# A change to a kernel

A Trainium2 kernel in raw Bass. Each change is traced through the code before it is run; then its result is given, and at the end why.

## The inputs

From the reference program:

~~~python
kernel_name = 'mk_gnn_preln_d1_gnn_r8_49c34e'
_drawn_inputs = setup_inputs
def setup_inputs(seed: int=0):
    np.random.seed(seed)
    _w = jnp.asarray
    def _rec_inputs():
        import jax
        import jax.numpy as jnp
        _gk = jax.random.key(seed)
        x = -0.000202 + 1 * jax.random.normal(jax.random.fold_in(_gk, 1), (12500, 128), jnp.float32)
        _s = jax.random.randint(jax.random.fold_in(_gk, 2), (200000,), 0, 12500, jnp.int32)
        _d = jax.random.randint(jax.random.fold_in(_gk, 3), (200000,), 0, 12500, jnp.int32)
        _loop = jnp.arange(12500, dtype=jnp.int32)
        src = jnp.concatenate([_s, _d, _loop])
        dst = jnp.concatenate([_d, _s, _loop])
        _o = jnp.argsort(dst, stable=True)
        src = src[_o]
        dst = dst[_o]
        edge_attr_64 = 0.000155561 + 1.00019 * jax.random.normal(jax.random.fold_in(_gk, 11), (412500, 64), jnp.float32)
        return (x, src, dst, edge_attr_64)
    x, src, dst, edge_attr_64 = _rec_inputs()
    def _L0_gnn_setup():
        import jax, jax.numpy as jnp
        import numpy as np
        N_NODES, N_EDGES = (6250, 75000)
        NODE_DIM, EDGE_DIM = (128, 64)
        H, HD = (4, 32)
        key = jax.random.key(seed)
        k = jax.random.split(key, 6)
        node_features = jax.random.normal(k[0], (N_NODES, NODE_DIM), jnp.float32)
        edge_indices = jax.random.randint(k[1], (2, N_EDGES), 0, N_NODES, jnp.int32)
        edge_features = jax.random.normal(k[2], (N_EDGES, EDGE_DIM), jnp.float32)
        W_node = jax.random.normal(k[3], (H * HD, NODE_DIM), jnp.float32) / np.sqrt(NODE_DIM).astype(np.float32)
        W_edge = jax.random.normal(k[4], (H * HD, EDGE_DIM), jnp.float32) / np.sqrt(EDGE_DIM).astype(np.float32)
        a = jax.random.normal(k[5], (H, 3 * HD), jnp.float32)
        return {'node_features': node_features, 'edge_indices': edge_indices, 'edge_features': edge_features, 'W_node': W_node, 'W_edge': W_edge, 'a': a}
    _L0_gnn_all = _L0_gnn_setup()
    _L0_gnn_in = {k: v for k, v in _L0_gnn_all.items() if k in ('W_node', 'W_edge', 'a')}
    del _L0_gnn_all
    return {'x': x, 'src': src, 'dst': dst, 'edge_attr_64': edge_attr_64, 'L0_gnn_W_node': _L0_gnn_in['W_node'], 'L0_gnn_W_edge': _L0_gnn_in['W_edge'], 'L0_gnn_a': _L0_gnn_in['a']}
def setup_inputs(seed=0):
    import zlib
    import numpy as np
    out = dict(_drawn_inputs(seed))
    spreads = {}
    factors = {}
    for name, (base, spread) in spreads.items():
        noise = np.random.default_rng([zlib.crc32(name.encode()), seed]).standard_normal(out[name].shape)
        drawn = base * np.exp(spread * noise) if base else spread * noise
        out[name] = jnp.asarray(drawn.astype(out[name].dtype))
    for name, factor in factors.items():
        out[name] = (out[name] * factor).astype(out[name].dtype)
    return out
~~~

## The kernel

This version passes the check below. Parts that the changes do not touch are left out, as marked.

~~~python
import concourse.bass as bass
from concourse import mybir
from contextlib import ExitStack
P = 128
N = 12500
E = 412500
D = 128
H = 4
HD = 32
K = 64
W = 98
NP = P * W
T = 3224
KB = 13
BLOCKS = T // KB
PAIRS2 = BLOCKS // 2
SLOTS = 4
HB = HD + 1
VAL = H * HB
ROW = VAL + H
COL = KB + 1
CL = 512
CE = P * T // CL
SENTINEL = 16000
BIG = 2.0 ** 126
EPS = 1e-5
NG = 7
STEPS = W // NG
UN = 8
ITERS = BLOCKS // UN
RING = 8
PIECES = 8
PT = T // PIECES
COUNTS = (0, 2, 4, 7, 12, 20, 29, 38, 47, 56, 65, 74, 83, 92, 99)
Q = 32
GW = P + Q
def graph_attention_kernel(nc, x, x_t, src, dstf, dst16, lasts, ends, first, ea, w_node, w_node_t, a_blk, we2,
                           ident_c, centre_c, cols_c, out):
    fp32, bf16, i32, i16 = mybir.dt.float32, mybir.dt.bfloat16, mybir.dt.int32, mybir.dt.int16
    ALU = mybir.AluOpType
    ACT = mybir.ActivationFunctionType
    ds = bass.ds
    rows = nc.dram_tensor("rows_scratch", [NP, ROW], fp32).ap()
    tnode_d = nc.dram_tensor("tnode_scratch", [NP, H], fp32).ap()
    rest_d = nc.dram_tensor("rest_scratch", [NP, 1], fp32).ap()
    tdst_d = nc.dram_tensor("tdst_scratch", [P * T + NP, H], fp32).ap()
    state_d = nc.dram_tensor("state_scratch", [P * T + 1, ROW], fp32).ap()
    ctx = ExitStack()
    with ctx:
        def sb(name, shape, dt):
            return ctx.enter_context(nc.sbuf_tensor(name, shape, dt))
        def ps(name, cols):
            return ctx.enter_context(nc.psum_tensor(name, [P, cols], fp32))
        def sem(name):
            return ctx.enter_context(nc.semaphore(name))
        big = sb("big", [P, T * H], fp32)
        td = big[:, :].rearrange("p (t h) -> p t h", h=H)
        hT = big[:, 0:NP]
        xr = big[:, 0:NP].rearrange("p (w d) -> p w d", d=D)
        idx = sb("idx", [P, 2, SLOTS * KB], i32)
        slots = sb("slots", [P, SLOTS * KB, ROW], fp32)
        V = sb("V", [P, 2, ROW * COL], fp32)
        R = sb("R", [P, 2, KB, ROW], fp32)
        eab = sb("eab", [P, 2, KB * P], fp32)
        pen = sb("pen", [P, BLOCKS, H, COL], bf16)
        pen_a = sb("pen_a", [P, T], bf16)
        att = sb("att", [P, H * COL], fp32)
        z = sb("z", [P, H * KB], fp32)
        z2 = sb("z2", [P, H * KB], fp32)
        dm = sb("dm", [P, H * KB], fp32)
        D1 = sb("D1", [P, 2, H * KB], fp32)
        D2 = sb("D2", [P, 2, H * COL], fp32)
        w_att = sb("w_att", [P, 4 * GW], fp32)
        ae_t = sb("ae_t", [P, KB * Q], fp32)
# ... lines 75 to 109 left out
        assert UN % (2 * SLOTS) == 0 and BLOCKS % UN == 0 and T % PIECES == 0
# ... lines 111 to 122 left out
        A = ps("A", 2048)
        ps_ae = [ps("ae0", 512), ps("ae1", 512)]
        ps_w = ps("wexp", 512)
        ps_x = ps("extra", 512)
        a_all = A[:, 0:VAL * COL]
        w_exp = [ps_w[:, 0:H * KB], ps_x[:, 0:H * KB]]
        var_p = [ps_x[:, 0:W // 2], ps_w[:, 0:W // 2]]
        centred = [A[:, k * 1024:k * 1024 + NG * P] for k in range(2)]
        WE = D + 2 * H
# ... lines 132 to 147 left out
        idx_dma = [sem(f"idx_dma{k}") for k in range(2)]
        ea_dma = [sem(f"ea_dma{k}") for k in range(2)]
        gather_dma = [sem(f"gather_dma{k}") for k in range(SLOTS)]
        store_dma = [sem(f"store_dma{k}") for k in range(2)]
        ae_done, ae_taken, d_ready, w_ready, a_ready, val_done, scanned, copied = (
            sem("ae_done"), sem("ae_taken"), sem("d_ready"), sem("w_ready"), sem("a_ready"), sem("val_done"),
            sem("scanned"), sem("copied"))
# ... lines 155 to 161 left out
        block = ctx.enter_context(nc.Block())
        def after(eng, s, v):
            if not (isinstance(v, int) and v <= 0):
                eng.wait_ge(s, v)
        def loop(eng, body):
            for q in range(UN):
                body(0, q)
            with eng.Fori(1, ITERS) as it:
                for q in range(UN):
                    body(it, q)
        EB = ITERS * UN
        hk = lambda a: a.rearrange("p (h t) -> p h t", h=H)
        vcols = lambda k: V[:, k, :].rearrange("p (c t) -> p c t", t=COL)
        mcols = lambda k: V[:, k, VAL * COL:ROW * COL]
        def tail_views():
            f = {}
            o = 0
            def take(n, parts=P):
                nonlocal o
                a = v_tail[0:parts, o:o + n]
                o += n
                return a
            f["pk"], f["pm"] = take(VAL), take(VAL)
            f["pw"], f["mk"] = take(P), take(P)
            f["mf"], f["e1"], f["e2"], f["sf"] = take(P + 1), take(P), take(P), take(P + 1)
            f["nm"] = take(P)
            assert o <= ROW * COL
            r0 = R[:, 0, :, :].rearrange("p a b -> p (a b)")
            q = 0
            def more(n, parts=P):
                nonlocal q
                a = r0[0:parts, q:q + n]
                q += n
                return a
            f["mf4"], f["g1"], f["g2"], f["sf4"] = more(P + 1, H), more(P, H), more(P, H), more(P + 1, H)
            f["cf"] = more(ROW)
            f["fx"] = more(3 * H)
            f["em"] = [more(NG * H).rearrange("p (w h) -> p w h", h=H) for _ in range(2)]
            f["tmp"] = more(VAL)
            f["den"] = more(H)
            f["dg"] = more(NG * H)
            assert q <= KB * ROW
            return f
        @block.sync
        def _(sp):
# ... lines 207 to 211 left out
            for g in range(STEPS):
                sp.dma_start(hT[:, g * NG * P:(g + 1) * NG * P], x_t[:, g * NG * P:(g + 1) * NG * P]).then_inc(loaded_x[g], 16)
            sp.dma_start(dst_s, dstf).then_inc(loaded_dst, 16)
            sp.dma_start(ends_s[:, :], ends).then_inc(loaded_ends, 16)
            sp.dma_start(first_i[:, :], first).then_inc(loaded_ends, 16)
# ... lines 217 to 219 left out
            sp.dma_start(idx[:, 0, :], src[:, 0:SLOTS * KB]).then_inc(idx_dma[0], 16)
# ... lines 221 to 224 left out
            for g in range(STEPS):
                sp.wait_ge(rows_ready, g + 1)
                sp.dma_start(rows.rearrange("(p w) r -> p w r", p=P)[:, g * NG:(g + 1) * NG, :], row_t[g % 2]).then_inc(rows_stored[g % 2], 16)
                if g == 6:
                    sp.wait_ge(tdst_filled, 64)
# ... lines 230 to 239 left out
            def store(b, k):
                sp.wait_ge(copied, b + 1)
                sp.dma_start(state_rows[:, ds(b * (KB * ROW), KB * ROW)], R[:, k, :, :].rearrange("p t r -> p (t r)")).then_inc(store_dma[k], 16)
            def body(it, q):
                i = it * UN + q
                if q % SLOTS == 0:
                    j = it * 2 + q // SLOTS
                    after(sp, gather_dma[SLOTS - 1], j * (16 * KB))
                    sp.dma_start(idx[:, 1 - q // SLOTS, :], src[:, ds(j * (SLOTS * KB) + SLOTS * KB, SLOTS * KB)]).then_inc(idx_dma[1 - q // SLOTS], 16)
                if q % 2 == 0:
                    d = it * (UN // 2) + q // 2
                    sp.wait_ge(ae_done, d + 1)
                    sp.dma_start(eab[:, q // 2 % 2, :], ea[ds(d * P + 2 * P, P), :]).then_inc(ea_dma[q // 2 % 2], 16)
                store(i, q % 2)
            loop(sp, body)
            sp.wait_ge(d_ready, EB)
            for k in range(2):
                sp.wait_ge(store_dma[k], 16 * (BLOCKS // 2))
# ... lines 258 to 267 left out
        def _(pool):
            def gather(buf, table, index, done):
                pool.indirect_dma_start(buf, None, table, bass.IndirectOffsetOnAxis(ap=index, axis=0)).then_inc(done, 16)
            def scatter(table, index, buf, done):
                pool.indirect_dma_start(table, bass.IndirectOffsetOnAxis(ap=index, axis=0), buf, None).then_inc(done, 16)
# ... lines 273 to 283 left out
            for g in range(STEPS):
                pool.wait_ge(put_ready, 1 if g < STEPS - 1 else 2)
                pool.wait_ge(rows_ready, g + 1)
                for n in range(NG):
                    k = g * NG + n
                    scatter(tdst_d[:, :], put_i[:, k:k + 1], tnode[:, k, :], scattered)
            pool.wait_ge(loaded_ends, 32)
            pool.wait_ge(tnode_stored, 16)
            gather(t_first[:, :], tnode_d[:, :], first_i[:, 0:1], first_dma)
            for k in range(2):
                pool.wait_ge(rows_stored[k], 16 * (STEPS // 2))
            def body(it, q):
                s = q % SLOTS
                if s == 0:
                    pool.wait_ge(idx_dma[q // SLOTS], it * 16 + 16)
                after(pool, val_done, it * UN + q - SLOTS + 1)
                pool.sem_inc(slots_taken, 1)
                for j in range(KB):
                    gather(slots[:, s * KB + j, :], rows[:, :], idx[:, q // SLOTS, s * KB + j:s * KB + j + 1], gather_dma[s])
            loop(pool, body)
            pool.wait_ge(rest_stored, 16)
            gather(x_first[:, :], x[:, :], first_i[:, 0:1], first_dma)
            gather(rest_first[:, :], rest_d[:, :], first_i[:, 0:1], first_dma)
            pool.wait_ge(flags_done, 1)
            pool.wait_ge(zero_stored, 16)
            for k in range(2):
                pool.wait_ge(store_dma[k], 16 * (BLOCKS // 2))
            pool.wait_ge(val_done, BLOCKS)
            gather(s_first[:, :], state_d[:, :], fe_i[:, 0:1], fix_gather)
            for g in range(STEPS):
                if g >= 7:
                    pool.wait_ge(group_done, g - 6)
                for n in range(NG):
                    k = g * NG + n
# ... lines 318 to 322 left out
        def _(act):
            act.wait_ge(half_done, 1)
            act.wait_ge(loaded_lasts, 32)
            def count_chunks(m):
                a, b = COUNTS[m], COUNTS[m + 1]
                for k in range(a, b):
                    nc.scalar.activation(junk_a[k % 9], last_b[:, :], ACT.Sign, bias=half_n[:, k:k + 1], scale=-1.0, accum_out=sgn[:, k:k + 1])
                act.drain()
                nc.scalar.activation(chunk_i[:, a:b], sgn[:, a:b], ACT.Copy, bias=CL / 2.0, scale=0.5).then_inc(chunk_ready, 1)
            def copy_weights():
                act.wait_ge(w_done, 1)
                act.wait_ge(consts, 1)
                nc.scalar.copy(w_ext[:, D:D + 2 * H], ps_x[:, 128:128 + 2 * H])
                for j in range(2):
                    last = nc.scalar.copy(w_att[j * K:(j + 1) * K, :].rearrange("p (a c) -> p a c", c=GW)[:, :, j * H:(j + 1) * H],
                                          ps_x[j * K:(j + 1) * K, 256:256 + H].rearrange("p (a c) -> p a c", a=1).broadcast_to([K, 4, H]))
                last.then_inc(w_copied, 1)
            def node_step(g):
                act.wait_ge(centre_done, g + 1)
                after(act, var_done, g - 1)
                nc.scalar.activation(sq[g % 2], centred[g % 2], ACT.Square)
                nc.scalar.activation(hT[:, g * NG * P:(g + 1) * NG * P], centred[g % 2], ACT.Relu).then_inc(squared, 1)
            def deviation(part):
                a, b = part * W // 2, (part + 1) * W // 2
                act.wait_ge(var_copied, part + 1)
                nc.scalar.activation(std[:, a:b], var_s[:, a:b], ACT.Sqrt).then_inc(std_done, 1)
# ... lines 349 to 356 left out
            deviation(1)
            act.wait_ge(pen_a_done, 1)
            act.wait_ge(pen_set, 1)
            for h in range(H):
                last = nc.scalar.activation(pen[:, :, h, 1:COL], pen_a[:, :].rearrange("p (b t) -> p b t", t=KB), ACT.Relu)
            last.then_inc(pen_done, 1)
            def body(it, q):
                i = it * UN + q
                v = q % 2
                act.wait_ge(d_ready, i + 1)
                after(act, val_done, i - 1)
                nc.scalar.activation(w_exp[v], D1[:, v, :], ACT.Exp).then_inc(w_ready, 1)
                after(act, scanned, i)
                nc.scalar.activation(a_all.rearrange("p (h v t) -> p h v t", h=H, v=HB),
                                     D2[:, v, :].rearrange("p (h a t) -> p h a t", h=H, a=1).broadcast_to([P, H, HB, COL]),
                                     ACT.Exp).then_inc(a_ready, 1)
            loop(act, body)
            act.wait_ge(mf_done, 1)
            f = tail_views()
            nc.scalar.activation(f["e1"], f["e1"], ACT.Exp)
            nc.scalar.activation(f["e2"], f["e2"], ACT.Exp)
            nc.scalar.activation(f["g1"], f["g1"], ACT.Exp)
            nc.scalar.activation(f["g2"], f["g2"], ACT.Exp).then_inc(fac_done, 1)
            act.wait_ge(fix_max, 1)
            nc.scalar.activation(f["fx"], f["fx"], ACT.Exp).then_inc(fix_exp, 1)
            for g in range(STEPS):
                act.wait_ge(get_dma[g], 16 * NG)
                after(act, group_done, g - 1)
                k = g * NG % 49
                nc.scalar.activation(f["em"][g % 2], slots[:, k:k + NG, VAL:ROW], ACT.Exp, scale=-1.0).then_inc(em_done, 1)
        @block.vector
        def _(dve):
# ... lines 389 to 393 left out
            nc.vector.memset(att[:, :], 0.0)
# ... lines 395 to 399 left out
            def count_within(k):
                dve.wait_ge(chunk_dma[k % RING], 16 * (k // RING + 1))
                nc.vector.tensor_scalar(junk_v[k % RING], ring[:, k % RING, :], cols[:, k:k + 1], None, ALU.is_lt, ALU.add,
                                        accum_out=within[:, k:k + 1]).then_inc(chunk_used, 1)
            def variance(part):
                a, b = part * W // 2, (part + 1) * W // 2
                dve.wait_ge(var_done, 7 * (part + 1))
                nc.vector.tensor_scalar(var_s[:, a:b], var_p[part], 1.0 / D, EPS, ALU.mult, ALU.add).then_inc(var_copied, 1)
# ... lines 408 to 434 left out
            def inverse_deviation():
                dve.wait_ge(std_done, 2)
                nc.vector.reciprocal(rstd[:, :], std[:, :])
                dve.drain()
                nc.vector.tensor_tensor(std[:, :], rstd[:, :], rstd[:, :], ALU.mult)
                dve.drain()
                nc.vector.tensor_tensor(std[:, :], std[:, :], var_s[:, :], ALU.mult)
                dve.drain()
                nc.vector.tensor_scalar(std[:, :], std[:, :], -0.5, 1.5, ALU.mult, ALU.add)
                dve.drain()
                nc.vector.tensor_tensor(rstd[:, :], rstd[:, :], std[:, :], ALU.mult)
                dve.drain()
            EARLY = W - NG
# ... lines 448 to 470 left out
            positions(EARLY, W, EARLY + 1)
            nc.vector.tensor_scalar(rest[:, :], deg[:, :], -1.0, float(E), ALU.mult, ALU.add).then_inc(rest_ready, 1)
            for g in range(1, STEPS):
                project_copy(g)
# ... lines 475 to 479 left out
            nc.vector.memset(pen[:, :, :, 0:1], -BIG).then_inc(pen_set, 1)
# ... lines 481 to 498 left out
            def targets(k):
                dve.wait_ge(td_dma[k], 16)
                a, b = k * PT, (k + 1) * PT
                if k == 0:
                    dve.wait_ge(first_dma, 16)
                    nc.vector.tensor_copy(td[:, 0, :], t_first[:, :])
                    dve.drain()
                for h in range(H):
                    nc.vector.tensor_tensor_scan(td[:, a:b, h], pen_a[:, a:b], td[:, a:b, h],
                                                 td[:, a - 1, h:h + 1] if k else -BIG, ALU.min, ALU.max)
            def logits(it, q):
                i = it * UN + q
                v = q % 2
                s = q % SLOTS
                if v == 0:
                    dve.wait_ge(ae_done, it * (UN // 2) + q // 2 + 1)
                    nc.vector.transpose(ae_t[:, :], ps_ae[q // 2 % 2][:, 0:KB * Q]).then_inc(ae_taken, 1)
                dve.wait_ge(gather_dma[s], it * (32 * KB) + 16 * KB * (q // SLOTS + 1))
                nc.vector.tensor_tensor(hk(z[:, :]), slots[:, s * KB:(s + 1) * KB, VAL:ROW].rearrange("p t h -> p h t"),
                                        td[:, ds(i * KB, KB), :].rearrange("p t h -> p h t"), ALU.add)
                dve.drain()
                nc.vector.tensor_tensor(hk(z2[:, :]), hk(z[:, :]),
                                        ae_t[:, :].rearrange("p (t c) -> p c t", c=Q)[:, v * H:(v + 1) * H, :], ALU.add)
                dve.drain()
                nc.vector.scalar_tensor_tensor(hk(att[:, :])[:, :, 1:COL], hk(z2[:, :]), 0.2, hk(z2[:, :]), ALU.mult, ALU.max)
                dve.drain()
                nc.vector.tensor_tensor_scan(mcols(v), pen[:, ds(i, 1), :, :].rearrange("p a h t -> p (a h t)"), att[:, :], 0.0, ALU.min, ALU.max)
                dve.drain()
                after(dve, a_ready, i - 1)
                nc.vector.tensor_tensor(hk(D1[:, v, :]), hk(att[:, :])[:, :, 1:COL], hk(mcols(v))[:, :, 1:COL], ALU.subtract)
                nc.vector.tensor_tensor(hk(dm[:, :]), hk(mcols(v))[:, :, 0:KB], hk(mcols(v))[:, :, 1:COL], ALU.subtract)
                nc.vector.tensor_copy(hk(att[:, :])[:, :, 0:1], hk(mcols(v))[:, :, KB:COL])
                dve.drain()
                nc.vector.scalar_tensor_tensor(hk(D2[:, v, :])[:, :, 1:COL], pen[:, ds(i, 1), :, 1:COL].rearrange("p a h t -> p (a h) t"),
                                               -BIG, hk(dm[:, :]), ALU.add, ALU.add)
                dve.drain().then_inc(d_ready, 1)
            def sums(b, k, s, fresh):
                dve.wait_ge(w_ready, b + 1)
                v4 = vcols(k)[:, 0:VAL, :].rearrange("p (h v) t -> p h v t", h=H)
                nc.vector.tensor_tensor(v4[:, :, :, 1:COL],
                                        slots[:, s * KB:(s + 1) * KB, 0:VAL].rearrange("p t (h v) -> p h v t", h=H),
                                        w_exp[k].rearrange("p (h a t) -> p h a t", h=H, a=1).broadcast_to([P, H, HB, KB]),
                                        ALU.mult).then_inc(val_done, 1)
                if fresh:
                    nc.vector.memset(vcols(k)[:, 0:VAL, 0:1], 0.0)
                else:
                    nc.vector.tensor_copy(vcols(k)[:, 0:VAL, 0:1], vcols(1 - k)[:, 0:VAL, KB:COL])
                dve.drain()
                dve.wait_ge(a_ready, b + 1)
                nc.vector.tensor_tensor_scan(V[:, k, 0:VAL * COL], a_all, V[:, k, 0:VAL * COL], 0.0, ALU.mult, ALU.add).then_inc(scanned, 1)
# ... lines 549 to 551 left out
            def body(it, q):
                logits(it, q)
                sums(it * UN + q, q % 2, q % SLOTS, isinstance(it, int) and q == 0)
                dve.drain()
                after(dve, store_dma[q % 2], it * (8 * UN) + 16 * (q // 2))
                nc.vector.tensor_copy(R[:, q % 2, :, :], vcols(q % 2)[:, :, 1:COL].rearrange("p c t -> p t c")).then_inc(copied, 1)
                if isinstance(it, int) and q < PIECES - 1:
                    targets(q + 1)
# ... lines 560 to 562 left out
            endc = vcols(1)[:, :, KB:COL].rearrange("p c a -> p (c a)")
            hv = lambda a: a.rearrange("p (h v) -> p h v", h=H)
            wide = lambda a, n: a.rearrange("p (h b) -> p h b", b=1).broadcast_to([P, H, n])
            nc.vector.tensor_copy(hv(f["pk"][:, 0:D]), hv(endc[:, 0:VAL])[:, :, 0:HD])
            nc.vector.tensor_copy(f["pk"][:, D:VAL].rearrange("p (h b) -> p h b", b=1), hv(endc[:, 0:VAL])[:, :, HD:HB])
            nc.vector.tensor_copy(hv(f["pm"][:, 0:D]), wide(endc[:, VAL:ROW], HD))
            nc.vector.tensor_copy(f["pm"][:, D:VAL], endc[:, VAL:ROW])
            nc.vector.tensor_copy(f["pw"], flag[:, 3:4].broadcast_to([P, P]))
            dve.wait_ge(store_dma[0], 16 * (BLOCKS // 2))
# ... lines 572 to 650 left out
        def _(pe):
# ... lines 652 to 656 left out
            def centring(g):
                pe.wait_ge(loaded_x[g], 16)
                after(pe, squared, g - 1)
                for a, b in ((0, 512), (512, NG * P)):
                    last = mm(centred[g % 2][:, a:b], centre[:, :], hT[:, g * NG * P + a:g * NG * P + b], start=True, stop=True)
                last.then_inc(centre_done, 1)
# ... lines 663 to 672 left out
            for g in range(STEPS):
                after(pe, rows_ready, g)
                for a, b, bank in proj:
                    for n in range(a, b):
                        last = mm(bank[:, (n - a) * WE:(n - a + 1) * WE], hT[:, (g * NG + n) * P:(g * NG + n + 1) * P], w_ext[:, :],
                                  start=True, stop=True)
                last.then_inc(projected, 1)
            pe.wait_ge(rows_ready, STEPS)
            def body(it, q):
                if q % 2 == 0:
                    k = q // 2 % 2
                    pe.wait_ge(ea_dma[k], it * 32 + 16 * (q // 4 + 1))
                    after(pe, ae_taken, it * (UN // 2) + q // 2 - 1)
                    for a in range(4):
                        last = mm(ps_ae[k][:, 0:KB * Q], w_att[:, a * P:(a + 1) * P], eab[:, k, a * KB * Q:(a + 1) * KB * Q],
                                  start=a == 0, stop=a == 3)
                    last.then_inc(ae_done, 1)
            loop(pe, body)
            f = tail_views()
            pe.wait_ge(end_packed, 1)
            tp(ps_ae[0][:, 0:P], f["pk"][:, 0:D], ident[:, :])
            tp(ps_ae[0][:, P:2 * P], f["pm"][:, 0:D], ident[:, :])
# ... lines 695 to 701 left out
def kernel(**inputs):
# ... lines 703 to 707 left out
    src = _np.asarray(inputs["src"])
    dst = _np.asarray(inputs["dst"])
    ea = _np.asarray(inputs["edge_attr_64"])
    w_node = _np.asarray(inputs["L0_gnn_W_node"])
    w_edge = _np.asarray(inputs["L0_gnn_W_edge"])
    att = _np.asarray(inputs["L0_gnn_a"])
    f4 = _np.float32
    xp = _np.zeros((NP, D), f4)
    xp[:N] = x
    xt = xp.reshape(P, W, D).transpose(2, 1, 0).reshape(D, NP)
    srcp = _np.zeros(P * T, _np.int32)
# ... lines 719 to 721 left out
    dst2 = dstp.reshape(P, T)
    dst512 = dstp.reshape(CL, CE)
# ... lines 724 to 728 left out
    eap = _np.zeros((P * T, K), f4)
    eap[:E] = ea
    eat = eap.reshape(4, Q, PAIRS2, 2, KB, K).transpose(2, 3, 5, 0, 4, 1).reshape(PAIRS2 * P, KB * P)
    eat = _np.concatenate([eat, _np.zeros((2 * P, KB * P), f4)])
# ... lines 733 to 740 left out
    given = {
        "x": xp, "x_t": xt, "src": _np.concatenate([srcp.reshape(P, T), _np.zeros((P, SLOTS * KB), _np.int32)], axis=1), "dstf": dst2.astype(f4), "dst16": dst512.astype(_np.int16),
# ... lines 743 to 748 left out
    for name, a in given.items():
        a = _np.ascontiguousarray(a)
        arrays[f"in_{name}_dram"] = a
        args.append(nc.dram_tensor(f"in_{name}_dram", a.shape, _mybir.dt.from_np(a.dtype), kind="ExternalInput").ap())
    args.append(nc.dram_tensor("out_0_dram", (NP + P, D), _mybir.dt.float32, kind="ExternalOutput").ap())
# ... lines 754 to 757 left out
~~~

## The check

Each version is built for the chip and then run in the instruction-level simulator with its race detector on. The run must end, and the outputs must be finite and agree with the reference within bounds. A version can fail by a data race, a semaphore race, a deadlock, NaN or inf, wrong values, a read of memory that it has not written, or a refusal by the build. The simulator fills memory that was never written with NaN and refuses most reads of bytes that still belong to an earlier tile.

## Change 1, to the kernel above

~~~diff
--- before.py
+++ after.py
@@ -13,8 +13,9 @@
 T = 3224
 KB = 13
 BLOCKS = T // KB
-PAIRS2 = BLOCKS // 2
-SLOTS = 4
+PAIRS = BLOCKS // 2
+PB = 2 * KB
+PCOL = PB + 1
 HB = HD + 1
 VAL = H * HB
 ROW = VAL + H
@@ -26,8 +27,8 @@
 EPS = 1e-5
 NG = 7
 STEPS = W // NG
-UN = 8
-ITERS = BLOCKS // UN
+UP = 4
+ITERS = PAIRS // UP
 RING = 8
 PIECES = 8
 PT = T // PIECES
@@ -57,19 +58,23 @@
         td = big[:, :].rearrange("p (t h) -> p t h", h=H)
         hT = big[:, 0:NP]
         xr = big[:, 0:NP].rearrange("p (w d) -> p w d", d=D)
-        idx = sb("idx", [P, 2, SLOTS * KB], i32)
-        slots = sb("slots", [P, SLOTS * KB, ROW], fp32)
-        V = sb("V", [P, 2, ROW * COL], fp32)
-        R = sb("R", [P, 2, KB, ROW], fp32)
+        idx = sb("idx", [P, 2, 2 * PB], i32)
+        slots = sb("slots", [P, 2 * PB, ROW], fp32)
+        V = sb("V", [P, 2, VAL * COL], fp32)
+        R = sb("R", [P, 2, PB, ROW], fp32)
         eab = sb("eab", [P, 2, KB * P], fp32)
-        pen = sb("pen", [P, BLOCKS, H, COL], bf16)
+        pen = sb("pen", [P, PAIRS, H, PCOL], bf16)
+        pen_end = sb("pen_end", [P, 2, H, COL], bf16)
         pen_a = sb("pen_a", [P, T], bf16)
-        att = sb("att", [P, H * COL], fp32)
-        z = sb("z", [P, H * KB], fp32)
-        z2 = sb("z2", [P, H * KB], fp32)
-        dm = sb("dm", [P, H * KB], fp32)
-        D1 = sb("D1", [P, 2, H * KB], fp32)
-        D2 = sb("D2", [P, 2, H * COL], fp32)
+        att = sb("att", [P, H * PCOL], fp32)
+        att_end = sb("att_end", [P, H * COL], fp32)
+        M = sb("M", [P, 2, H * PCOL], fp32)
+        z = sb("z", [P, H * PB], fp32)
+        z2 = sb("z2", [P, H * PB], fp32)
+        dm = sb("dm", [P, H * PB], fp32)
+        D1 = sb("D1", [P, 2, H * PB], fp32)
+        D2 = sb("D2", [P, 2, H * 2 * COL], fp32)
+        D2_end = sb("D2_end", [P, 2, H * COL], fp32)
         w_att = sb("w_att", [P, 4 * GW], fp32)
         ae_t = sb("ae_t", [P, KB * Q], fp32)
         w_ext = sb("w_ext", [P, D + 2 * H], fp32)
@@ -107,7 +112,7 @@
         flag = sb("flag", [P, 8], fp32)
         fe_i = sb("fe_i", [P, 1], i32)
         fix_i = sb("fix_i", [P, 1], i32)
-        assert UN % (2 * SLOTS) == 0 and BLOCKS % UN == 0 and T % PIECES == 0
+        assert UP % 4 == 0 and PAIRS % UP == 0 and T % PIECES == 0
         slot_flat = slots[:, :, :].rearrange("p a b -> p (a b)")
         sq = [slot_flat[:, k * NG * P:(k + 1) * NG * P] for k in range(2)]
         row_t = [slot_flat[:, 2 * NG * P + k * NG * ROW:2 * NG * P + (k + 1) * NG * ROW].rearrange("p (w r) -> p w r", r=ROW)
@@ -125,7 +130,7 @@
         ps_w = ps("wexp", 512)
         ps_x = ps("extra", 512)
         a_all = A[:, 0:VAL * COL]
-        w_exp = [ps_w[:, 0:H * KB], ps_x[:, 0:H * KB]]
+        w_exp = [ps_w[:, 0:H * PB], ps_x[:, 0:H * PB]]
         var_p = [ps_x[:, 0:W // 2], ps_w[:, 0:W // 2]]
         centred = [A[:, k * 1024:k * 1024 + NG * P] for k in range(2)]
         WE = D + 2 * H
@@ -147,7 +152,8 @@
         td_dma = [sem(f"td_dma{k}") for k in range(PIECES)]
         idx_dma = [sem(f"idx_dma{k}") for k in range(2)]
         ea_dma = [sem(f"ea_dma{k}") for k in range(2)]
-        gather_dma = [sem(f"gather_dma{k}") for k in range(SLOTS)]
+        gather_dma = [sem(f"gather_dma{k}") for k in range(2)]
+        gather_end = [sem(f"gather_end{k}") for k in range(2)]
         store_dma = [sem(f"store_dma{k}") for k in range(2)]
         ae_done, ae_taken, d_ready, w_ready, a_ready, val_done, scanned, copied = (
             sem("ae_done"), sem("ae_taken"), sem("d_ready"), sem("w_ready"), sem("a_ready"), sem("val_done"),
@@ -164,15 +170,18 @@
             if not (isinstance(v, int) and v <= 0):
                 eng.wait_ge(s, v)
         def loop(eng, body):
-            for q in range(UN):
+            for q in range(UP):
                 body(0, q)
-            with eng.Fori(1, ITERS) as it:
-                for q in range(UN):
+            with eng.Fori(1, ITERS - 1) as it:
+                for q in range(UP):
                     body(it, q)
-        EB = ITERS * UN
+            for q in range(UP):
+                body(ITERS - 1, q)
+        def at_end(it, q):
+            return isinstance(it, int) and it == ITERS - 1 and q == UP - 1
+        STORES = [16 * (PAIRS // 2), 16 * (PAIRS // 2 + 1)]
         hk = lambda a: a.rearrange("p (h t) -> p h t", h=H)
         vcols = lambda k: V[:, k, :].rearrange("p (c t) -> p c t", t=COL)
-        mcols = lambda k: V[:, k, VAL * COL:ROW * COL]
         def tail_views():
             f = {}
             o = 0
@@ -185,7 +194,7 @@
             f["pw"], f["mk"] = take(P), take(P)
             f["mf"], f["e1"], f["e2"], f["sf"] = take(P + 1), take(P), take(P), take(P + 1)
             f["nm"] = take(P)
-            assert o <= ROW * COL
+            assert o <= VAL * COL
             r0 = R[:, 0, :, :].rearrange("p a b -> p (a b)")
             q = 0
             def more(n, parts=P):
@@ -217,7 +226,7 @@
             sp.wait_ge(zeroed, 1)
             sp.dma_start(state_d[P * T:P * T + 1, :], zero_row[:, :]).then_inc(zero_stored, 16)
             td_rows = tdst_d[0:P * T, :].rearrange("(p t) h -> p (t h)", p=P)
-            sp.dma_start(idx[:, 0, :], src[:, 0:SLOTS * KB]).then_inc(idx_dma[0], 16)
+            sp.dma_start(idx[:, 0, :], src[:, 0:2 * PB]).then_inc(idx_dma[0], 16)
             sp.wait_ge(filled, 1)
             for k in range(H):
                 sp.wait_ge(centre_done, 8 + k)
@@ -237,24 +246,26 @@
                 a, b = k * PT * H, (k + 1) * PT * H
                 sp.dma_start(big[:, a:b], td_rows[:, a:b]).then_inc(td_dma[k], 16)
             state_rows = state_d[0:P * T, :].rearrange("(p t) r -> p (t r)", p=P)
-            def store(b, k):
-                sp.wait_ge(copied, b + 1)
-                sp.dma_start(state_rows[:, ds(b * (KB * ROW), KB * ROW)], R[:, k, :, :].rearrange("p t r -> p (t r)")).then_inc(store_dma[k], 16)
             def body(it, q):
-                i = it * UN + q
-                if q % SLOTS == 0:
-                    j = it * 2 + q // SLOTS
-                    after(sp, gather_dma[SLOTS - 1], j * (16 * KB))
-                    sp.dma_start(idx[:, 1 - q // SLOTS, :], src[:, ds(j * (SLOTS * KB) + SLOTS * KB, SLOTS * KB)]).then_inc(idx_dma[1 - q // SLOTS], 16)
+                p = it * UP + q
                 if q % 2 == 0:
-                    d = it * (UN // 2) + q // 2
-                    sp.wait_ge(ae_done, d + 1)
-                    sp.dma_start(eab[:, q // 2 % 2, :], ea[ds(d * P + 2 * P, P), :]).then_inc(ea_dma[q // 2 % 2], 16)
-                store(i, q % 2)
+                    j = it * 2 + q // 2
+                    after(sp, gather_dma[1], j * (16 * PB))
+                    sp.dma_start(idx[:, 1 - q // 2, :], src[:, ds(j * (2 * PB) + 2 * PB, 2 * PB)]).then_inc(idx_dma[1 - q // 2], 16)
+                sp.wait_ge(ae_done, p + 1)
+                sp.dma_start(eab[:, q % 2, :], ea[ds(p * P + 2 * P, P), :]).then_inc(ea_dma[q % 2], 16)
+                if at_end(it, q):
+                    for v in range(2):
+                        sp.wait_ge(copied, p + 1 + v)
+                        a, b = (p * 2 + v) * (KB * ROW), (p * 2 + v + 1) * (KB * ROW)
+                        sp.dma_start(state_rows[:, a:b], R[:, 1, v * KB:(v + 1) * KB, :].rearrange("p t r -> p (t r)")).then_inc(store_dma[1], 16)
+                else:
+                    sp.wait_ge(copied, p + 1)
+                    sp.dma_start(state_rows[:, ds(p * (PB * ROW), PB * ROW)], R[:, q % 2, :, :].rearrange("p t r -> p (t r)")).then_inc(store_dma[q % 2], 16)
             loop(sp, body)
-            sp.wait_ge(d_ready, EB)
+            sp.wait_ge(d_ready, PAIRS + 1)
             for k in range(2):
-                sp.wait_ge(store_dma[k], 16 * (BLOCKS // 2))
+                sp.wait_ge(store_dma[k], STORES[k])
             for m in range(STEPS // 2):
                 a, b = m * 2 * NG, (m + 1) * 2 * NG
                 sp.dma_start(xr[:, a:b, :], x.rearrange("(p w) d -> p w d", p=P)[:, a:b, :]).then_inc(x_again[m], 16)
@@ -293,13 +304,13 @@
             for k in range(2):
                 pool.wait_ge(rows_stored[k], 16 * (STEPS // 2))
             def body(it, q):
-                s = q % SLOTS
-                if s == 0:
-                    pool.wait_ge(idx_dma[q // SLOTS], it * 16 + 16)
-                after(pool, val_done, it * UN + q - SLOTS + 1)
+                if q % 2 == 0:
+                    pool.wait_ge(idx_dma[q // 2], it * 16 + 16)
+                after(pool, val_done, it * (2 * UP) + 2 * q - 2)
                 pool.sem_inc(slots_taken, 1)
-                for j in range(KB):
-                    gather(slots[:, s * KB + j, :], rows[:, :], idx[:, q // SLOTS, s * KB + j:s * KB + j + 1], gather_dma[s])
+                for j in range(PB):
+                    k = q % 2 * PB + j
+                    gather(slots[:, k, :], rows[:, :], idx[:, q // 2, k:k + 1], gather_end[j // KB] if at_end(it, q) else gather_dma[q % 2])
             loop(pool, body)
             pool.wait_ge(rest_stored, 16)
             gather(x_first[:, :], x[:, :], first_i[:, 0:1], first_dma)
@@ -307,7 +318,7 @@
             pool.wait_ge(flags_done, 1)
             pool.wait_ge(zero_stored, 16)
             for k in range(2):
-                pool.wait_ge(store_dma[k], 16 * (BLOCKS // 2))
+                pool.wait_ge(store_dma[k], STORES[k])
             pool.wait_ge(val_done, BLOCKS)
             gather(s_first[:, :], state_d[:, :], fe_i[:, 0:1], fix_gather)
             for g in range(STEPS):
@@ -358,18 +369,39 @@
             act.wait_ge(pen_a_done, 1)
             act.wait_ge(pen_set, 1)
             for h in range(H):
-                last = nc.scalar.activation(pen[:, :, h, 1:COL], pen_a[:, :].rearrange("p (b t) -> p b t", t=KB), ACT.Relu)
+                nc.scalar.activation(pen_end[:, :, h, 1:COL], pen_a[:, T - PB:T].rearrange("p (b t) -> p b t", t=KB), ACT.Relu)
+                last = nc.scalar.activation(pen[:, :, h, 1:PCOL], pen_a[:, :].rearrange("p (b t) -> p b t", t=PB), ACT.Relu)
             last.then_inc(pen_done, 1)
+            def decay(d2):
+                nc.scalar.activation(a_all.rearrange("p (h v t) -> p h v t", h=H, v=HB),
+                                     d2.rearrange("p h (a t) -> p h a t", a=1).broadcast_to([P, H, HB, COL]), ACT.Exp).then_inc(a_ready, 1)
+            def copy_sums(k, v):
+                return nc.scalar.copy(R[:, k, v * KB:(v + 1) * KB, 0:VAL], vcols(v)[:, :, 1:COL].rearrange("p c t -> p t c"))
             def body(it, q):
-                i = it * UN + q
-                v = q % 2
-                act.wait_ge(d_ready, i + 1)
-                after(act, val_done, i - 1)
-                nc.scalar.activation(w_exp[v], D1[:, v, :], ACT.Exp).then_inc(w_ready, 1)
-                after(act, scanned, i)
-                nc.scalar.activation(a_all.rearrange("p (h v t) -> p h v t", h=H, v=HB),
-                                     D2[:, v, :].rearrange("p (h a t) -> p h a t", h=H, a=1).broadcast_to([P, H, HB, COL]),
-                                     ACT.Exp).then_inc(a_ready, 1)
+                p = it * UP + q
+                k = q % 2
+                if at_end(it, q):
+                    for v in range(2):
+                        act.wait_ge(d_ready, p + 1 + v)
+                        nc.scalar.activation(w_exp[1 - v][:, 0:H * KB], D1[:, 1 - v, 0:H * KB], ACT.Exp).then_inc(w_ready, 1)
+                        decay(hk(D2_end[:, v, :]))
+                        if v == 0:
+                            act.wait_ge(store_dma[1], 16 * (p // 2))
+                        nc.scalar.copy(R[:, 1, v * KB:(v + 1) * KB, VAL:ROW], hk(M[:, 1 - v, 0:H * COL])[:, :, 1:COL].rearrange("p h t -> p t h"))
+                        act.wait_ge(scanned, 2 * p + 1 + v)
+                        copy_sums(1, v).then_inc(copied, 1)
+                    return
+                act.wait_ge(d_ready, p + 1)
+                nc.scalar.activation(w_exp[k], D1[:, k, :], ACT.Exp).then_inc(w_ready, 1)
+                d2 = D2[:, k, :].rearrange("p (h v t) -> p h v t", h=H, v=2)
+                decay(d2[:, :, 0, :])
+                act.wait_ge(scanned, it * (2 * UP) + 2 * q + 1)
+                decay(d2[:, :, 1, :])
+                after(act, store_dma[k], it * (8 * UP) + 16 * (q // 2))
+                nc.scalar.copy(R[:, k, :, VAL:ROW], hk(M[:, k, :])[:, :, 1:PCOL].rearrange("p h t -> p t h"))
+                copy_sums(k, 0)
+                act.wait_ge(scanned, it * (2 * UP) + 2 * q + 2)
+                copy_sums(k, 1).then_inc(copied, 1)
             loop(act, body)
             act.wait_ge(mf_done, 1)
             f = tail_views()
@@ -391,6 +423,7 @@
             nc.vector.memset(ones[:, :], 1.0)
             nc.vector.memset(w_att[:, :], 0.0)
             nc.vector.memset(D2[:, :, :], -BIG)
+            nc.vector.memset(D2_end[:, :, :], -BIG)
             nc.vector.memset(att[:, :], 0.0)
             for k in range(2):
                 nc.vector.memset(row_t[k], 1.0)
@@ -477,6 +510,7 @@
             nc.vector.tensor_tensor(pick[:, :], pick[:, :], none_f[:, :], ALU.mult)
             dve.drain()
             nc.vector.scalar_tensor_tensor(get_i[:, :], cnt[:, 1:W + 1], -1.0, pick[:, :], ALU.add, ALU.add)
+            nc.vector.memset(pen_end[:, :, :, 0:1], -BIG)
             nc.vector.memset(pen[:, :, :, 0:1], -BIG).then_inc(pen_set, 1)
             dve.wait_ge(loaded_ends, 32)
             nc.vector.tensor_scalar(junk_w, dst_s, ends_s[:, 1:2], None, ALU.is_equal, ALU.add, accum_out=flag[:, 4:5])
@@ -506,69 +540,83 @@
                 for h in range(H):
                     nc.vector.tensor_tensor_scan(td[:, a:b, h], pen_a[:, a:b], td[:, a:b, h],
                                                  td[:, a - 1, h:h + 1] if k else -BIG, ALU.min, ALU.max)
-            def logits(it, q):
-                i = it * UN + q
-                v = q % 2
-                s = q % SLOTS
-                if v == 0:
-                    dve.wait_ge(ae_done, it * (UN // 2) + q // 2 + 1)
-                    nc.vector.transpose(ae_t[:, :], ps_ae[q // 2 % 2][:, 0:KB * Q]).then_inc(ae_taken, 1)
-                dve.wait_ge(gather_dma[s], it * (32 * KB) + 16 * KB * (q // SLOTS + 1))
-                nc.vector.tensor_tensor(hk(z[:, :]), slots[:, s * KB:(s + 1) * KB, VAL:ROW].rearrange("p t h -> p h t"),
-                                        td[:, ds(i * KB, KB), :].rearrange("p t h -> p h t"), ALU.add)
-                dve.drain()
-                nc.vector.tensor_tensor(hk(z2[:, :]), hk(z[:, :]),
-                                        ae_t[:, :].rearrange("p (t c) -> p c t", c=Q)[:, v * H:(v + 1) * H, :], ALU.add)
-                dve.drain()
-                nc.vector.scalar_tensor_tensor(hk(att[:, :])[:, :, 1:COL], hk(z2[:, :]), 0.2, hk(z2[:, :]), ALU.mult, ALU.max)
-                dve.drain()
-                nc.vector.tensor_tensor_scan(mcols(v), pen[:, ds(i, 1), :, :].rearrange("p a h t -> p (a h t)"), att[:, :], 0.0, ALU.min, ALU.max)
-                dve.drain()
-                after(dve, a_ready, i - 1)
-                nc.vector.tensor_tensor(hk(D1[:, v, :]), hk(att[:, :])[:, :, 1:COL], hk(mcols(v))[:, :, 1:COL], ALU.subtract)
-                nc.vector.tensor_tensor(hk(dm[:, :]), hk(mcols(v))[:, :, 0:KB], hk(mcols(v))[:, :, 1:COL], ALU.subtract)
-                nc.vector.tensor_copy(hk(att[:, :])[:, :, 0:1], hk(mcols(v))[:, :, KB:COL])
-                dve.drain()
-                nc.vector.scalar_tensor_tensor(hk(D2[:, v, :])[:, :, 1:COL], pen[:, ds(i, 1), :, 1:COL].rearrange("p a h t -> p (a h) t"),
-                                               -BIG, hk(dm[:, :]), ALU.add, ALU.add)
+            def logits(p, k, u, v, n, a, a_next, pen_u, d2):
+                dve.drain()
+                h1 = lambda t, c: t[:, 0:H * c].rearrange("p (h t) -> p h t", h=H)
+                zv, z2v, m, av = h1(z, n), h1(z2, n), h1(M[:, u, :], n + 1), h1(a, n + 1)
+                nc.vector.tensor_tensor(zv, slots[:, k * PB + v * KB:k * PB + v * KB + n, VAL:ROW].rearrange("p t h -> p h t"),
+                                        td[:, ds(p * PB + v * KB, n), :].rearrange("p t h -> p h t"), ALU.add)
+                dve.drain()
+                ae = ae_t[:, :].rearrange("p (t c) -> p c t", c=Q)[:, v * H:v * H + n // KB * H, :].rearrange("p (b h) t -> p b h t", h=H)
+                halves = lambda t: t[:, 0:H * n].rearrange("p (h b t) -> p b h t", h=H, t=KB)
+                nc.vector.tensor_tensor(halves(z2), halves(z), ae, ALU.add)
+                dve.drain()
+                nc.vector.scalar_tensor_tensor(av[:, :, 1:n + 1], z2v, 0.2, z2v, ALU.mult, ALU.max)
+                dve.drain()
+                nc.vector.tensor_tensor_scan(M[:, u, 0:H * (n + 1)], pen_u.rearrange("p a h t -> p (a h t)"), a[:, 0:H * (n + 1)], 0.0, ALU.min, ALU.max)
+                dve.drain()
+                nc.vector.tensor_tensor(h1(D1[:, u, :], n), av[:, :, 1:n + 1], m[:, :, 1:n + 1], ALU.subtract)
+                nc.vector.tensor_tensor(h1(dm, n), m[:, :, 0:n], m[:, :, 1:n + 1], ALU.subtract)
+                nc.vector.tensor_copy(hk(a_next)[:, :, 0:1], m[:, :, n:n + 1])
+                dve.drain()
+                nc.vector.scalar_tensor_tensor(d2.rearrange("p (h b t) -> p h b t", h=H, t=COL)[:, :, :, 1:COL],
+                                               pen_u.rearrange("p a h t -> p (a h) t")[:, :, 1:n + 1].rearrange("p h (b t) -> p h b t", t=KB),
+                                               -BIG, h1(dm, n).rearrange("p h (b t) -> p h b t", t=KB), ALU.add, ALU.add)
                 dve.drain().then_inc(d_ready, 1)
-            def sums(b, k, s, fresh):
-                dve.wait_ge(w_ready, b + 1)
-                v4 = vcols(k)[:, 0:VAL, :].rearrange("p (h v) t -> p h v t", h=H)
-                nc.vector.tensor_tensor(v4[:, :, :, 1:COL],
-                                        slots[:, s * KB:(s + 1) * KB, 0:VAL].rearrange("p t (h v) -> p h v t", h=H),
-                                        w_exp[k].rearrange("p (h a t) -> p h a t", h=H, a=1).broadcast_to([P, H, HB, KB]),
-                                        ALU.mult).then_inc(val_done, 1)
+            def sums(k, v, w4, ready, fresh):
+                v4 = vcols(v).rearrange("p (h v) t -> p h v t", h=H)
+                a = k * PB + v * KB
+                nc.vector.tensor_tensor(v4[:, :, :, 1:COL], slots[:, a:a + KB, 0:VAL].rearrange("p t (h v) -> p h v t", h=H),
+                                        w4.rearrange("p h (a t) -> p h a t", a=1).broadcast_to([P, H, HB, KB]), ALU.mult).then_inc(val_done, 1)
                 if fresh:
-                    nc.vector.memset(vcols(k)[:, 0:VAL, 0:1], 0.0)
+                    nc.vector.memset(vcols(v)[:, :, 0:1], 0.0)
                 else:
-                    nc.vector.tensor_copy(vcols(k)[:, 0:VAL, 0:1], vcols(1 - k)[:, 0:VAL, KB:COL])
-                dve.drain()
-                dve.wait_ge(a_ready, b + 1)
-                nc.vector.tensor_tensor_scan(V[:, k, 0:VAL * COL], a_all, V[:, k, 0:VAL * COL], 0.0, ALU.mult, ALU.add).then_inc(scanned, 1)
+                    if v:
+                        dve.drain()
+                    nc.vector.tensor_copy(vcols(v)[:, :, 0:1], vcols(1 - v)[:, :, KB:COL])
+                dve.drain()
+                dve.wait_ge(a_ready, ready)
+                nc.vector.tensor_tensor_scan(V[:, v, :], a_all, V[:, v, :], 0.0, ALU.mult, ALU.add).then_inc(scanned, 1)
             dve.wait_ge(pen_done, 1)
             targets(0)
             dve.drain()
             def body(it, q):
-                logits(it, q)
-                sums(it * UN + q, q % 2, q % SLOTS, isinstance(it, int) and q == 0)
-                dve.drain()
-                after(dve, store_dma[q % 2], it * (8 * UN) + 16 * (q // 2))
-                nc.vector.tensor_copy(R[:, q % 2, :, :], vcols(q % 2)[:, :, 1:COL].rearrange("p c t -> p t c")).then_inc(copied, 1)
-                if isinstance(it, int) and q < PIECES - 1:
-                    targets(q + 1)
+                p = it * UP + q
+                k = q % 2
+                dve.wait_ge(ae_done, p + 1)
+                nc.vector.transpose(ae_t[:, :], ps_ae[k][:, 0:KB * Q]).then_inc(ae_taken, 1)
+                if at_end(it, q):
+                    for v in range(2):
+                        dve.wait_ge(gather_end[v], 16 * KB)
+                        logits(p, k, 1 - v, v, KB, att_end, att_end, pen_end[:, v:v + 1, :, :], D2_end[:, v, :])
+                        dve.wait_ge(w_ready, p + 1 + v)
+                        if v == 0:
+                            dve.wait_ge(copied, p)
+                        sums(k, v, hk(w_exp[1 - v][:, 0:H * KB]), 2 * p + 1 + v, False)
+                    return
+                dve.wait_ge(gather_dma[k], it * (16 * PB * UP // 2) + 16 * PB * (q // 2 + 1))
+                logits(p, k, k, 0, PB, att, att_end if isinstance(it, int) and it == ITERS - 1 and q == UP - 2 else att, pen[:, ds(p, 1), :, :], D2[:, k, :])
+                dve.wait_ge(w_ready, p + 1)
+                after(dve, copied, p)
+                for v in range(2):
+                    sums(k, v, hk(w_exp[k])[:, :, v * KB:(v + 1) * KB], it * (2 * UP) + 2 * q + 1 + v, isinstance(p, int) and p == 0 and v == 0)
+                if isinstance(p, int) and p < UP:
+                    for m in range(2 * q + 1, min(2 * q + 3, PIECES)):
+                        targets(m)
             loop(dve, body)
             dve.drain()
             f = tail_views()
-            endc = vcols(1)[:, :, KB:COL].rearrange("p c a -> p (c a)")
+            end_v = vcols(1)[:, :, KB:COL].rearrange("p c a -> p (c a)")
+            end_m = hk(M[:, 0, 0:H * COL])[:, :, KB:COL].rearrange("p h a -> p (h a)")
             hv = lambda a: a.rearrange("p (h v) -> p h v", h=H)
             wide = lambda a, n: a.rearrange("p (h b) -> p h b", b=1).broadcast_to([P, H, n])
-            nc.vector.tensor_copy(hv(f["pk"][:, 0:D]), hv(endc[:, 0:VAL])[:, :, 0:HD])
-            nc.vector.tensor_copy(f["pk"][:, D:VAL].rearrange("p (h b) -> p h b", b=1), hv(endc[:, 0:VAL])[:, :, HD:HB])
-            nc.vector.tensor_copy(hv(f["pm"][:, 0:D]), wide(endc[:, VAL:ROW], HD))
-            nc.vector.tensor_copy(f["pm"][:, D:VAL], endc[:, VAL:ROW])
+            dve.wait_ge(copied, PAIRS)
+            nc.vector.tensor_copy(hv(f["pk"][:, 0:D]), hv(end_v)[:, :, 0:HD])
+            nc.vector.tensor_copy(f["pk"][:, D:VAL].rearrange("p (h b) -> p h b", b=1), hv(end_v)[:, :, HD:HB])
+            nc.vector.tensor_copy(hv(f["pm"][:, 0:D]), wide(end_m, HD))
+            nc.vector.tensor_copy(f["pm"][:, D:VAL], end_m)
             nc.vector.tensor_copy(f["pw"], flag[:, 3:4].broadcast_to([P, P]))
-            dve.wait_ge(store_dma[0], 16 * (BLOCKS // 2))
+            dve.wait_ge(store_dma[0], STORES[0])
             nc.vector.memset(f["mf"], 0.0)
             nc.vector.memset(f["mf4"], 0.0)
             nc.vector.memset(f["sf"], 0.0)
@@ -679,14 +727,14 @@
                 last.then_inc(projected, 1)
             pe.wait_ge(rows_ready, STEPS)
             def body(it, q):
-                if q % 2 == 0:
-                    k = q // 2 % 2
-                    pe.wait_ge(ea_dma[k], it * 32 + 16 * (q // 4 + 1))
-                    after(pe, ae_taken, it * (UN // 2) + q // 2 - 1)
-                    for a in range(4):
-                        last = mm(ps_ae[k][:, 0:KB * Q], w_att[:, a * P:(a + 1) * P], eab[:, k, a * KB * Q:(a + 1) * KB * Q],
-                                  start=a == 0, stop=a == 3)
-                    last.then_inc(ae_done, 1)
+                k = q % 2
+                p = it * UP + q
+                pe.wait_ge(ea_dma[k], it * (8 * UP) + 16 * (q // 2 + 1))
+                after(pe, ae_taken, p - 1)
+                for a in range(4):
+                    last = mm(ps_ae[k][:, 0:KB * Q], w_att[:, a * P:(a + 1) * P], eab[:, k, a * KB * Q:(a + 1) * KB * Q],
+                              start=a == 0, stop=a == 3)
+                last.then_inc(ae_done, 1)
             loop(pe, body)
             f = tail_views()
             pe.wait_ge(end_packed, 1)
@@ -728,7 +776,7 @@
     ends[:-1, 3] = dst2[1:, 0]
     eap = _np.zeros((P * T, K), f4)
     eap[:E] = ea
-    eat = eap.reshape(4, Q, PAIRS2, 2, KB, K).transpose(2, 3, 5, 0, 4, 1).reshape(PAIRS2 * P, KB * P)
+    eat = eap.reshape(4, Q, PAIRS, 2, KB, K).transpose(2, 3, 5, 0, 4, 1).reshape(PAIRS * P, KB * P)
     eat = _np.concatenate([eat, _np.zeros((2 * P, KB * P), f4)])
     a_blk = _np.zeros((P, 3 * H), f4)
     for h in range(H):
@@ -739,7 +787,7 @@
     cols[:, W + 1] = _np.arange(P) * T
     cols[:, W + 2] = NP + _np.arange(P)
     given = {
-        "x": xp, "x_t": xt, "src": _np.concatenate([srcp.reshape(P, T), _np.zeros((P, SLOTS * KB), _np.int32)], axis=1), "dstf": dst2.astype(f4), "dst16": dst512.astype(_np.int16),
+        "x": xp, "x_t": xt, "src": _np.concatenate([srcp.reshape(P, T), _np.zeros((P, 2 * PB), _np.int32)], axis=1), "dstf": dst2.astype(f4), "dst16": dst512.astype(_np.int16),
         "lasts": dst512[:, -1].astype(f4).reshape(1, CL), "ends": ends, "first": dst2[:, 0:1], "ea": eat,
         "w_node": w_node, "w_node_t": w_node.T, "a_blk": a_blk, "we2": _np.concatenate([w_edge, w_edge], axis=1),
         "ident": _np.eye(P, dtype=f4), "centre": (_np.eye(P) - 1.0 / P).astype(f4), "cols": cols,
~~~

### Trace

1. The diff, in order.
   - Constants: PAIRS=124, PB=26, PCOL=27, UP=4, ITERS=31; SLOTS, UN and PAIRS2 go.
   - SBUF: `slots` stays at 52 rows. `R` doubles, `V` loses its maximum columns to a new `M`, and `pen_end`, `att_end`, `D2_end` appear.
   - PSUM: `w_exp` grows to 104 columns per bank.
   - Semaphores: `gather_dma` shrinks to two, `gather_end` is new, `copied` moves to ScalarE.
   - `loop` peels the last iteration; `at_end` marks p=123.
   - SP: idx, eab and store bodies work per pair. Pool: 26 gathers per pair.
   - ScalarE: one w exp, two `decay` calls, copies into `R`.
   - VectorE: `logits` per pair, `sums` per half, `targets` two at a time. Tail reads, PE body and host arrays follow.

2. Space. `R` grows from 14144 to 28288 bytes, `V` shrinks by 448, `pen` goes from 27776 to 26784, and the small tiles add under 2 KiB. Lines 75 to 109 are left out, so the total cannot be formed. The tail takes 1162 columns against VAL*COL=1848, and 882 columns of `R[:, 0]`; both fit.

3. Do the gathers wait for the right bytes? Pool waits for `val_done` 2p-2, which is both halves of pair p-2, the last user of that slot half. Each pair adds 26*16=416. VectorE waits for 832*it + 416*(q//2+1): p=0 gives 416, p=2 gives 832, p=4 gives 1248. The last pair uses `gather_end[j // KB]`, 13*16=208 each, matching `16 * KB`. `val_done` totals 248=BLOCKS. These counts agree.

4. Can an idx reload overtake a gather? SP at p=2j reloads the buffer of pairs 2j-2 and 2j-1. It has already passed `copied` 2j in the previous body, and that needs VectorE to have seen both pairs' gathers land. The last reload reads columns 3224 to 3276 of a 3276-column array. `idx_dma[q // 2]` at it*16+16 matches one load per buffer per iteration. Closed.

5. Attention terms. PE waits for `ea_dma` 32*it+16*(q//2+1), and for `ae_taken` p-1 before reusing a bank. Initial eab loads are among lines left out. SP's last eab read ends at row 126*128, the padded size. The transpose is followed by the drain that opens `logits`, and the two halves are channels 0:4 and 4:8 of each Q group. Closed.

6. Operand shapes. The D2 `scalar_tensor_tensor` has views with h, b, t. The Trainium skill's scalar-operand page says a three-pattern 3-D layout has no immediate, so is a refusal near? Output strides 28, 14, 1 merge to (14, 1); pen's 27, 13, 1 merge to (27, 1); dm is contiguous. Each is expressible in two dimensions. Whether the builder merges them is not printed, so no refusal follows. The z2 add is a tensor_tensor with three free dims, as the value multiply already uses.

7. Is ScalarE's removed `val_done` wait missed? `w_exp[k]` was read by the sums of pair p-2. `d_ready` p+1 is issued after the sums of p-1 and several drains, so those reads are over. `decay` half 0 overwrites A after `d_ready` p+1, which follows the scans of p-1; half 1 waits for `scanned` 2p+1. VectorE waits for `a_ready` 2p+1+v. Bank ps_w or ps_x is never written while VectorE reads the same one. Closed.

8. Reuse of `M`, `V` and `R`. `logits(p)` overwrites `M[:, k]`; VectorE passed `copied` p-1 in the body before, so pair p-2 has been copied out. The multiply into `V` follows `copied` p. ScalarE waits for `store_dma[k]` 32*it+16*(q//2), that is 16 per earlier store of that half. At p=123 it waits for 16*61=976, the 61 odd pairs before. STORES are 16*62 and 16*63, matching 62 and 61+2 stores. Closed.

9. The peeled pair. p=122 puts its carry in `att_end` column 0; p=123 runs halves in `M[:, 1]`, then `M[:, 0]`. Writing `M[:, 0]` follows `copied` 123, so pair 122 is out. `d_ready` and `copied` end at 125; SP waits for 125. The tail waits for `copied` 124, enough for half 0's copy out of `V[:, 0]`; half 1 is only read. `pen_end` and `D2_end` are set before the loop. No cycle: ScalarE's second `d_ready` wait comes after half 0's `scanned`, which needs only `a_ready` already given.

10. Same-engine orders on VectorE. In `sums`, half 1 reads `vcols(0)` column KB, just scanned; the code drains for it even though a multiply stands between. Does the new `targets` pairing keep that care? For q=0 the loop runs m=1 then m=2, with no drain between. `targets(1)` scans h=0..3 over columns 403:806. `targets(2)` then starts h=0 with `td[:, a - 1, h:h + 1]`, column 805, written by `targets(1)` h=0. Between stand three scans of other heads and `dve.wait_ge(td_dma[k], 16)`, which waits for a load, not for the scan.

11. Is that read ordered? Formerly one `targets` ran per body, so the drains of a whole `logits` lay between neighbours. Now they lie only between q values: pairs (1,2), (3,4) and (5,6) have none. The Trainium skill's VectorE page says the pipeline flush does not make a same-engine read-after-write safe, and a per-partition scalar operand is exactly its stale case. It also says one intervening op removed the staleness in the measurement, and three stand here, so values would probably be right. But no drain or semaphore orders the pair, and a race detector looks for that.

12. Remaining `targets` uses. All seven pieces are done by q=3; piece 1 is first needed by pair 15. The drain at the start of `logits` covers later reads of `td`.

13. Weighing. Counts, banks, carries and the peeled pair all close. Left open: the undrained read of `td` column a-1 in back-to-back `targets`, met first at p=0 and present on every schedule. A data race is the most likely failure. If the detector accepts the engine's order across intervening scans, the version passes, with the D2 views and the unseen space as smaller risks.

Verdict before the run: it fails with a data race (chance of passing: 45 in 100).

### Result

The version failed with a data race.

~~~text
RaceCondition: Single-core race (core 0)
READ(big) without proper synchronization with prior op WRITE(big) which is DVE instruction #297, but this READ is only synchronized with DVE instructions through #295.
Prior Instruction I-3262 : DVE TensorScalarPtr wait:S[td_dma1]>=16 out=[dt.float32@big_set+1612:[[12896, 128], [4, 403]]] in=[dt.bfloat16@pen_a_set+403:[[3224, 128], [1, 403]], dt.float32@big_set+1608:[[12896, 128], [1, 1]], dt.float32@big_set+1612:[[12896, 128], [4, 403]]] op0=AluOpType.min reverse0=False op1=AluOpType.max reverse1=False apply_transpose=False is_tensor_scalar_addr=False is_scalar_tensor_tensor=True is_tensor_tensor_scan=True negate_second_output=False 
Current Instruction I-3267 : DVE TensorScalarPtr wait:S[td_dma2]>=16 out=[dt.float32@big_set+3224:[[12896, 128], [4, 403]]] in=[dt.bfloat16@pen_a_set+806:[[3224, 128], [1, 403]], dt.float32@big_set+3220:[[12896, 128], [1, 1]], dt.float32@big_set+3224:[[12896, 128], [4, 403]]] op0=AluOpType.min reverse0=False op1=AluOpType.max reverse1=False apply_transpose=False is_tensor_scalar_addr=False is_scalar_tensor_tensor=True is_tensor_tensor_scan=True negate_second_output=False 
~~~

## Trying a fix

Steps 10 and 11 found this: I-3262 is `targets(1)` for head 0, DVE instruction #297, whose last written element is 1612 + 4*402 = 3220; I-3267, `targets(2)`, reads 3220 while ordered only through #295. A drain between the two calls must order them.

~~~diff
--- before.py
+++ after.py
@@ -604,4 +604,5 @@
                     for m in range(2 * q + 1, min(2 * q + 3, PIECES)):
                         targets(m)
+                        dve.drain()
             loop(dve, body)
             dve.drain()
~~~

The drain finishes all four scans of one piece before the next piece reads their last column, so pairs (1,2), (3,4) and (5,6) are all ordered. It changes no semaphore count and no memory, and VectorE waits for nothing from another engine there, so no deadlock arises. The race came early in the loop; later code, such as the peeled pair, the tail and the numerical comparison, may still hide a fault. Chance of passing: 83 in 100.

The patched version passed the check.

The run confirms that a drain between the pieces satisfies the race detector, and that no later fault of the check was hidden behind it; the patched version was not run on a chip. The patch cures the fault. The drains after pieces 1, 3 and 5 make the missing order; those after 2, 4, 6 and 7 only repeat what the drain opening `logits` gives. It keeps two `targets` calls in each of the first three bodies.

## Why change 1 failed

A scan that takes another scan's last column as its scalar needs a drain or a semaphore between them, as the checker's message requires; a wait on a load orders neither scan. Before the change, the drains of the next `logits` stood between neighbouring pieces. The Trainium skill's measurement found one intervening VectorE op enough, so on that evidence a stale read is unlikely here, though the same page says that AWS's compiler also treats a same-engine read-after-write as needing a semaphore; this scan pair itself was not run on a chip.

The trace in hindsight. The forecast was right, by the real cause: step 10 found the pair and step 11 decided it. Step 2 is false: "the small tiles add under 2 KiB". The new and grown ones (`pen_end`, `att`, `att_end`, `M`, `z`, `z2`, `dm`, `D1`, `D2`, `D2_end`) add 3456 bytes. The "only" in step 9 is too narrow: before half 0's scan VectorE also waits for `w_ready` 124 and `copied` 123, both given by then, so there is still no cycle. Step 2 on space and step 5 on the initial eab loads rested on left-out lines. Step 6 left open whether the builder accepts the D2 views. The build got through to the simulator, so space and those views are settled for the builder; the pass of the patched version settles the counts in the simulator.

To carry over. When a change brings two VectorE instructions closer together, check that a drain or semaphore still orders what the second reads of the first's output, such as a carry column read as the next scan's scalar; a wait on a load, or other scans between, did not satisfy the checker here.
